# A change to a kernel

A Trainium2 kernel in raw Bass. Each change is traced through the code before it is run; then its result is given, and at the end why.

## The kernel

This version passes the check below. Parts that the changes do not touch are left out, as marked.

~~~python
import math
from contextlib import ExitStack
import concourse.bass as bass
from concourse import mybir
F32 = mybir.dt.float32
BF16 = mybir.dt.bfloat16
I32 = mybir.dt.int32
ALU = mybir.AluOpType
ACT = mybir.ActivationFunctionType
AX = mybir.AxisListType
P = 128
D = 128
HEADS = 8
# ... lines 14 to 19 left out
PS_BANKS = 8
BANK = 512
GROUP = BANK // P
def ceil_div(a, b):
    return -(-a // b)
# ... lines 25 to 29 left out
    def __init__(self, handle):
        self.handle, self.value = handle, 0
    def up(self):
        self.value += 1
        return self.handle
def build(nc, x_in, src_in, dst_in, attr_in, ew_in, dist_in, W0, b0, W1, b1, W2, b2,
          G1, c1, G2, c2, Wq, bq, Wk, bk, Wv, bv, Wo, bo, lam, Wl, bl, Wr, out):
    N = x_in.shape[0]
    E = src_in.shape[0]
    NB = ceil_div(N, P)
    NP = NB * P
    LAST = N - (NB - 1) * P
    NT = ceil_div(E, P)
    OVER = NT * P - E
    QUADS = 4
    NS = ceil_div(NT + NB - 1, QUADS * GROUP) * QUADS * GROUP
    SR = ceil_div(NS, P)
    SRW = SR * P
    QS = NS // QUADS
    WHOLE = (NT - 1) * P
    FIELDS = 5
    DST, BEFORE, AFTER, SRC, WEIGHT = range(FIELDS)
    groups = [(lo, min(NB, lo + GROUP)) for lo in range(0, NB, GROUP)]
    NGR = len(groups)
    ctx = ExitStack()
    with ctx:
        def sb(name, shape, dt=F32):
            return ctx.enter_context(nc.sbuf_tensor(name, shape, dt))
# ... lines 58 to 66 stand in the diff
        table = [nc.dram_tensor(f"table{i}", [NP, D], F32).ap() for i in range(2)]
        ident = sb("ident", [P, P])
        iota_f = sb("iota_f", [P, P])
        iota_b = sb("iota_b", [P, P], BF16)
        busy_rows = sb("busy_rows", [P, BANK], BF16)
        X = sb("X", [P, NB, D])
        QV = sb("QV", [P, NB, D])
        ACCW = 3 * 3 * HEADS
        SOFT = 3 * HEADS
        work = sb("work", [P, max(QUADS * NB * ACCW, 2 * NB * D)])
        AGG = work[:, 0:NB * D].rearrange("p (b d) -> p b d", b=NB)
        Y = work[:, NB * D:2 * NB * D].rearrange("p (b d) -> p b d", b=NB)
        soft_acc = work[:, 0:QUADS * NB * ACCW].rearrange("p (q b c) -> p q b c", q=QUADS, b=NB)
        rel_col = sb("rel_col", [P, SRW])
        end_col = sb("end_col", [P, SRW])
        ew_col = sb("ew_col", [P, SRW])
        src_col = sb("src_col", [P, SRW], I32)
# ... lines 84 to 91 stand in the diff
        dis = sb("dis", [P, NB])
        deg = sb("deg", [P, NB])
        inv_cnt = sb("inv_cnt", [P, NB])
        ln_mv = sb("ln_mv", [P, NB, 2])
        ln_rstd = sb("ln_rstd", [P, NB])
        ln_shift = sb("ln_shift", [P, NB])
        step_no = sb("step_no", [P, SR])
        part_no = sb("part_no", [P, 1])
# ... lines 100 to 105 stand in the diff
        SLOTS = 10
        HOTS = 4
        gath = sb("gath", [P, SLOTS, D])
        hot = sb("hot", [P, 2 * HOTS, P])
# ... lines 110 to 121 stand in the diff
        psum = ctx.enter_context(nc.psum_tensor("psum", [P, PS_BANKS, BANK], F32))
        first_last = pool[0:1, 0:2 * NT].bitcast(I32).rearrange("a (k t) -> a k t", k=2)
        DR = max(d for d in range(1, P + 1) if E % d == 0)
        DC = E // DR
# ... lines 126 to 138 left out
        plan_t = hot[0:PLAN * SR, 0, :].bitcast(I32)
        step_rows = work[:, 0:SR * FIELDS * P].bitcast(I32).rearrange("p (s f) -> p s f", s=SR)
        raw_field = step_rows.rearrange("p s (f e) -> p s f e", f=FIELDS)
        ew_f = step_rows.bitcast(F32).rearrange("p s (f e) -> p s f e", f=FIELDS)[:, :, WEIGHT, :]
# ... lines 143 to 152 stand in the diff
        parts = pool[:, 0:SRW * PARTS // 2].bitcast(BF16).rearrange("p (s k) -> p s k", k=PARTS)
        rest = pool[:, SRW * 2:SRW * 3]
# ... lines 155 to 164 left out
        for lo in range(0, NS, BY_VECTOR + BY_SCALAR):
# ... lines 166 to 169 left out
        DEG_HALVES = sum(len(b) > 0 for _, b in DEG_ROUNDS)
        tr = pool[:, 0:4 * BANK].rearrange("p (k n) -> p k n", k=4)
        stage = pool[:, 4 * BANK:8 * BANK].rearrange("p (k n) -> p k n", k=4)
        square = pool[:, 8 * BANK:9 * BANK]
# ... lines 174 to 180 stand in the diff
        def take(n, *shape):
            size = n * math.prod(shape)
# ... lines 183 to 202 left out
        ROUNDS = QS // GROUP
        NG = ROUNDS * QUADS
        B_ATTR, B_QS, B_QD, B_K, B_END, B_SUM = range(6)
        B_LOGIT = (6, 7)
        ON_VECTOR = 2
# ... lines 208 to 216 left out
        def bias_of(name, n):
            return spread(bias[:, BI[name], :].rearrange("p (a d) -> p a d", a=1), 1, n)
        def col_bc(col, lo, hi):
            return spread(col[:, lo:hi].rearrange("p (b a) -> p b a", a=1), 2, D)
# ... lines 221 to 228 left out
        lam_made = sem("lam_made")
        ends_loaded = sem("ends_loaded")
# ... lines 231 to 236 stand in the diff
        offsets_made = sem("offsets_made")
        offsets_turned = sem("offsets_turned")
        offsets_spread = sem("offsets_spread")
        plan_made = sem("plan_made")
        tile_idx_made = sem("tile_idx_made")
# ... lines 242 to 254 left out
        cols_made = sem("cols_made")
# ... lines 256 to 273 left out
        pass_sems = [sem(f"pass_{k}") for k in ("hot", "multiplied", "freed", "added")]
        class Norm:
            def __init__(self, nth):
                self.var, self.root, self.shift, self.normed = norm_sems
                self.before = nth * NGR
        class Dense:
            def __init__(self, nth):
# ... lines 281 to 304 stand in the diff
        runs_clear = sem("runs_clear")
        rel_here = [sem(f"rel_here{i}") for i in range(3)]
# ... lines 307 to 311 left out
        qsrc_turned = sem("qsrc_turned")
# ... lines 313 to 332 left out
        m_scaled = sem("m_scaled")
        num_scaled = sem("num_scaled")
# ... lines 335 to 341 stand in the diff
        out_stored = sem("out_stored")
        def group_steps(g):
            first = (g % QUADS) * QS + (g // QUADS) * GROUP
            return range(first, first + GROUP)
        def load_plan(kind, which, first, n, top, reason):
            return nc.values_load_multi_w_load_instructions(
                plan_reg[which:which + 1, first:first + n], engines=[kind], min_val=0, max_val=top,
                skip_runtime_bounds_check_because=reason)[1]
# ... lines 350 to 355 stand in the diff
                         allow_slow_non_contiguous=True).then_inc(ends_loaded, 16)
            sp.dma_start(first_last[:, 1, 0:NT - 1], flat_row[:, P - 1:WHOLE:P],
                         allow_slow_non_contiguous=True).then_inc(ends_loaded, 16)
            sp.dma_start(first_last[:, 1, NT - 1:NT], flat_row[:, E - 1:E]).then_inc(ends_loaded, 16)
            fields = edge_tiles.rearrange("t (f e) -> t f e", f=FIELDS)
            for field, flat in ((DST, dst_in), (SRC, src_in), (WEIGHT, ew_in.bitcast(I32))):
# ... lines 362 to 364 left out
                sp.dma_start(fields[NT - 1:NT, field, skip:P],
                             flat[E - P + skip:E].rearrange("(t e) -> t e", t=1)).then_inc(tiles_written, 16)
            before, after = fields[:, BEFORE, :], fields[:, AFTER, :]
            sp.dma_start(before[1:NT - 1, :], dst_in[P - 1:WHOLE - 1].rearrange("(t e) -> t e", e=P)).then_inc(tiles_written, 16)
            sp.dma_start(before[0:1, 1:P], dst_in[0:P - 1].rearrange("(t e) -> t e", t=1)).then_inc(tiles_written, 16)
            sp.dma_start(before[NT - 1:NT, :], dst_in[E - P - 1:E - 1].rearrange("(t e) -> t e", t=1)).then_inc(tiles_written, 16)
# ... lines 371 to 376 stand in the diff
            sp.dma_start(before[0:1, 0:1], minus_row[:, 0:1]).then_inc(tiles_written, 16)
            sp.dma_start(after[NT - 1:NT, P - 1:P], minus_row[:, 0:1]).then_inc(tiles_written, 16)
# ... lines 379 to 385 left out
            sp.dma_start(plan_reg[:, :], plan_rows[:, 0:NS]).then_inc(plan_loaded, 16)
            sp.wait_ge(masks_made, 1)
# ... lines 388 to 393 stand in the diff
            sp.dma_start(att_tiles[0:NT - 1, :], att_flat[0:WHOLE].rearrange("(t e) -> t e", e=P)).then_inc(att_tiled, 16)
            sp.dma_start(att_tiles[NT - 1:NT, :], att_flat[E - P:E].rearrange("(t e) -> t e", t=1)).then_inc(att_tiled, 16)
            sp.wait_ge(att_rows_here, 16 * SR)
            sp.dma_start(step_masks[2].rearrange("(s p) e -> p s e", p=P), att_rows).then_inc(att_masks_stored, 16)
            def store(dest, source, ready, before, which):
                for g, (lo, hi) in enumerate(groups):
                    sp.wait_ge(ready, before + g + 1)
                    sp.dma_start(dest[lo * P:hi * P, :].rearrange("(b p) d -> p b d", p=P),
                                 source[:, lo:hi, :]).then_inc(stored[which], 16)
# ... lines 403 to 410 stand in the diff
                whole = min(hi, NB - 1)
                if whole > lo:
# ... lines 413 to 457 left out
        def gpsimd(gp):
# ... lines 459 to 478 left out
            for i in range(SR):
                gp.indirect_dma_start(
                    out=step_rows[:, i, :], out_offset=None, in_=edge_tiles[:, :],
                    in_offset=bass.IndirectOffsetOnAxis(ap=tile_idx[:, i:i + 1], axis=0),
# ... lines 483 to 489 left out
            for i in range(SR):
                gp.indirect_dma_start(
                    out=att_rows[:, i, :], out_offset=None, in_=att_tiles[:, :],
                    in_offset=bass.IndirectOffsetOnAxis(ap=tile_idx[:, i:i + 1], axis=0),
                    bounds_check=NT - 1, oob_is_err=False).then_inc(att_rows_here, 16)
# ... lines 495 to 501 stand in the diff
            gp.wait_ge(norm_att.shift, norm_att.before + NGR)
            gp.memset(work[:, NB * D:], 0.0).then_inc(work_clear, 1)
            gp.wait_ge(q_dense.turned, q_dense.before + NGR)
            gp.wait_ge(norm_att.normed, norm_att.before + NGR)
# ... lines 506 to 511 stand in the diff
                    if n >= SLOTS:
                        gp.wait_ge(qsrc_turned, n - SLOTS + 1)
                    gp.indirect_dma_start(
                        out=q_src[:, n % SLOTS, :], out_offset=None, in_=table[0][:, :],
                        in_offset=bass.IndirectOffsetOnAxis(ap=src_col[:, s:s + 1], axis=0),
                        bounds_check=NP - 1, oob_is_err=False).then_inc(qsrc_here[n % SLOTS], 16)
            for q in range(QUADS):
                gp.wait_ge(m_scaled, q + 1)
                gp.tensor_tensor(soft_acc[:, q, :, 2 * SOFT:3 * SOFT], soft_acc[:, q, :, 2 * SOFT:3 * SOFT],
                                 soft_acc[:, q, :, 0:SOFT], ALU.mult).then_inc(num_scaled, 1)
            gathers(gp, 5, table[1], passes[4])
        def gathers(gp, which, source, steps):
# ... lines 524 to 536 stand in the diff
            for name in ("off", "dgap"):
                for lo in range(0, NT, BANK):
                    hi = min(NT, lo + BANK)
# ... lines 540 to 546 stand in the diff
            pe.wait_ge(masks_made, 1)
            for n, (arr, dest, lo, hi) in enumerate(COLS):
                if n >= 4:
                    pe.wait_ge(cols_made, n - 3)
                for i in range(lo, hi):
                    ins = pe.transpose(psum[:, n % 4, (i - lo) * P:(i - lo + 1) * P], arr[:, i, :], ident[:, :])
# ... lines 553 to 570 left out
            for n, (k, lo, hi) in enumerate(DEG_TURNS):
                if k > 0 and lo == 0:
                    pe.wait_ge(deg_t_made, n)
                    for i in range(SR):
                        ins = pe.matmul(psum[:, 2, 0:NB], deg_t[:, i, :], block_hot[:, i, :], start=(i == 0), stop=(i == SR - 1))
                    ins.then_inc(deg_summed, 1)
                for i in range(lo, hi):
                    ins = pe.transpose(psum[:, lo // GROUP, (i - lo) * P:(i - lo + 1) * P], deg_of[:, k, i * P:(i + 1) * P],
# ... lines 579 to 581 left out
            for i in range(SR):
                ins = pe.matmul(psum[:, 3, 0:NB], deg_t[:, i, :], block_hot[:, i, :], start=(i == 0), stop=(i == SR - 1))
            ins.then_inc(deg_summed, 1)
            pe.wait_ge(weights_loaded, WEIGHTS_LOADED)
            pe.wait_ge(dis_made, 1)
            for k, name in enumerate(["Wq", "Wk", "Wv", "Wo", "Wl", "Wr"]):
                if k >= 1:
# ... lines 589 to 611 stand in the diff
                given(g)
                for k, source in enumerate(sources):
                    if g >= 2:
                        pe.wait_ge(d.copied, d.before + (g - 2) * K + k + 1)
# ... lines 616 to 625 stand in the diff
                elif g == 0 and d.before:
                    pe.wait_ge(d.drained, d.before)
                for i in range(hi - lo):
                    for k, w in enumerate(names):
# ... lines 630 to 642 stand in the diff
                if g >= 1:
                    pe.wait_ge(attr_copied, g)
                for j in range(GROUP):
                    n = g * GROUP + j
# ... lines 647 to 689 left out
            def ends_sum(c):
# ... lines 691 to 697 left out
                for q in range(QUADS):
                    ins = pe.matmul(psum[:, B_SUM, q * ACCW:(q + 1) * ACCW].rearrange("p (k c) -> p k c", k=3),
# ... lines 700 to 706 left out
            for g in range(NG + 2 * QUADS + 2):
# ... lines 708 to 712 left out
                if g < NG:
                    logits(g)
                if 0 <= c < NG:
                    ends_sum(c)
# ... lines 717 to 723 stand in the diff
            for g in range(NGR):
                norm_root(act, norm_x, g)
            act.wait_ge(iota_b_made, 1)
            act.wait_ge(cols_made, len(COLS))
            for n, (_, by_scalar) in enumerate(DEG_ROUNDS):
# ... lines 729 to 733 left out
                for i, s in enumerate(by_scalar):
                    act.activation(hot_b[:, first + i, :], iota_b[:, :], ACT.Abs, scale=-1.0,
                                   bias=rel_col[:, s:s + 1]).then_inc(scalar_order.up(), 1)
# ... lines 737 to 739 left out
            for g in range(NGR):
                normalise(act, norm_x, AGG, g)
            act.wait_ge(deg_clamped, 1)
            act.activation(dis[:, :], dis[:, :], ACT.Sqrt).then_inc(deg_root, 1)
            for k, name in enumerate(["Wq", "Wk", "Wv", "Wo", "Wl", "Wr"]):
# ... lines 745 to 751 stand in the diff
                    normalise(act, norm_gin, AGG, g - 1)
            normalise(act, norm_gin, AGG, NGR - 1)
            dense_copies(act, gin_1, 1, ACT.Copy)
# ... lines 755 to 767 left out
            def again(g):
                lo, hi = groups[g]
                for b in range(lo, hi):
                    ins = act.activation(AGG[:, b, :], X[:, b, :], ACT.Relu, bias=ln_shift[:, b:b + 1], scale=ln_rstd[:, b:b + 1])
# ... lines 772 to 791 left out
        def normalise(act, norm, dest, g):
            lo, hi = groups[g]
            act.wait_ge(norm.shift, norm.before + g + 1)
# ... lines 795 to 801 stand in the diff
                for k in range(K):
                    act.wait_ge(d.turned, d.before + g * K + k + 1)
# ... lines 804 to 810 stand in the diff
                    copy(g + 1)
                if after:
                    after(g)
        def attention_scalar(act):
            def block_rows(g):
                blocks = load_blocks(mybir.EngineType.Activation, group_steps(g)[0], GROUP)
# ... lines 817 to 865 left out
            for g in range(NG + 2 * QUADS + 2):
# ... lines 867 to 875 left out
                part_round, part = divmod(g - 1, QUADS)
                if 1 <= part_round <= ROUNDS and part in (1, 2):
                    softmax_exp(part_round - 1, part)
        def vector(v):
            own = vector_order
            def settle():
                v.wait_ge(own.handle, own.value)
            v.wait_ge(iotas_made, 3)
            v.tensor_scalar(ident[:, :], iota_f[:, :], part_no[:, 0:1], None, ALU.is_equal).then_inc(ident_made, 1)
            v.tensor_copy(iota_b[:, :], iota_f[:, :]).then_inc(iota_b_made, 1)
            v.memset(busy_rows[:, :], 1.0)
            v.memset(ones_row[:, :], 1.0)
            v.memset(minus_row[:, :], -1).then_inc(minus_made, 1)
            v.memset(X[:, NB - 1, :], 0.0).then_inc(x_tail_clear, 1)
            v.memset(lam_row, 0.0).then_inc(own.up(), 1)
            settle()
            v.wait_ge(weights_loaded, WEIGHTS_LOADED)
            v.tensor_scalar(lam_row, lam_row, lam_col[0:DR, 0:1], None, ALU.add).then_inc(lam_made, 1)
# ... lines 894 to 934 stand in the diff
                v.wait_ge(gin_2.drained, gin_2.before + g + 1)
                v.tensor_tensor(X[:, lo:hi, :], X[:, lo:hi, :], AGG[:, lo:hi, :], ALU.add).then_inc(own.up(), 1)
                norm_feed(v, norm_att, g)
            for g, (lo, hi) in enumerate(groups):
                v.wait_ge(q_dense.multiplied, q_dense.before + g + 1)
                v.tensor_tensor(QV[:, lo:hi, :], product_of(g), bias_of("bq", hi - lo), ALU.add).then_inc(q_dense.drained, 1)
            attention_vector(v)
            join_vector(v, own, settle)
            for g, (lo, hi) in enumerate(groups):
                v.wait_ge(v_dense.multiplied, v_dense.before + g + 1)
                v.tensor_tensor(QV[:, lo:hi, :], product_of(g), bias_of("bv", hi - lo), ALU.add).then_inc(v_dense.drained, 1)
                v.wait_ge(v_dense.drained, v_dense.before + g + 1)
                for b in range(lo, hi):
                    by_head = QV[:, b, :].rearrange("p (h d) -> p h d", h=HEADS)
                    ins = v.tensor_tensor(by_head, by_head,
                                          spread(score[:, b, :].rearrange("p (h a) -> p h a", a=1), 2, HEAD_DIM), ALU.mult)
                ins.then_inc(v_weighted, 1)
            for g, (lo, hi) in enumerate(groups):
# ... lines 953 to 955 left out
                v.tensor_tensor(st, product_of(g), bias_of("bo", n), ALU.add).then_inc(o_dense.drained, 1)
                v.wait_ge(o_dense.drained, o_dense.before + g + 1)
                v.scalar_tensor_tensor(st, st, SLOPE, st, ALU.mult, ALU.max).then_inc(own.up(), 1)
                settle()
                v.tensor_tensor(X[:, lo:hi, :], X[:, lo:hi, :], st, ALU.add).then_inc(own.up(), 1)
# ... lines 961 to 972 stand in the diff
                st = stage[:, g % 4, 0:n * P].rearrange("p (b d) -> p b d", b=n)
                v.wait_ge(square_root, g + 1)
                v.reciprocal(nrm[:, lo:hi], nrm[:, lo:hi]).then_inc(own.up(), 1)
                settle()
# ... lines 977 to 990 stand in the diff
                v.tensor_tensor(sq, st, st, ALU.mult).then_inc(own.up(), 1)
                settle()
                v.tensor_reduce(nrm[:, lo:hi], sq, AX.X, ALU.add).then_inc(own.up(), 1)
                settle()
# ... lines 995 to 1001 stand in the diff
        def plan_vector(v, own, settle):
# ... lines 1003 to 1038 left out
            settle()
            v.tensor_scalar(tile_of[:, :], tile_of[:, :], -1.0, None, ALU.add).then_inc(own.up(), 1)
# ... lines 1041 to 1046 stand in the diff
            v.wait_ge(plan_turned, 1)
            v.tensor_copy(plan_t[:, :], psum[0:PLAN * SR, 4, 0:P]).then_inc(plan_t_made, 1)
        def step_rows_vector(v, own, settle):
            v.wait_ge(step_rows_here, 16 * SR)
# ... lines 1051 to 1056 stand in the diff
            settle()
            v.tensor_scalar(rel, rel, -1.0, float(P), ALU.max, ALU.min).then_inc(own.up(), 1)
            settle()
            v.tensor_scalar(valid, rel, 0.0, None, ALU.is_ge).then_inc(own.up(), 1)
# ... lines 1061 to 1142 left out
        def norm_begin(v, norm, g):
            lo, hi = groups[g]
            for b in range(lo, hi):
                ins = v.bn_stats(ln_stat[:, b, :], X[:, b, :])
            ins.then_inc(vector_order.up(), 1)
            v.wait_ge(vector_order.handle, vector_order.value)
            for b in range(lo, hi):
                ins = v.bn_aggr(ln_mv[:, b, :], ln_stat[:, b, :])
# ... lines 1151 to 1160 left out
        def norm_feed(v, norm, g):
            v.wait_ge(vector_order.handle, vector_order.value)
            norm_begin(v, norm, g)
            if g >= 1:
# ... lines 1165 to 1189 stand in the diff
                if g >= 2:
                    v.wait_ge(qdst_expanded, GROUP * (g - 1))
                v.tensor_scalar(expand[:, g % 2, :], rel_all[:, g % 3, :].bitcast(BF16), part_no[:, 0:1], None,
                                ALU.is_equal).then_inc(expanded, 1)
# ... lines 1194 to 1206 left out
            def settle(value):
                v.wait_ge(own.handle, value)
# ... lines 1209 to 1342 left out
        args.append(nc.dram_tensor(name, a.shape, mybir.dt.from_np(a.dtype), kind="ExternalInput").ap())
    out = nc.dram_tensor("out", arrays["x"].shape, F32, kind="ExternalOutput").ap()
    build(nc, *args, out)
    result = run_bass_kernel_spmd(nc, [arrays], core_ids=[0])
    return result.results[0]["out"]
~~~

## The check

Each version is built for the chip and then run in the instruction-level simulator with its race detector on. The run must end, and the outputs must be finite and agree with the reference within bounds. A version can fail by a data race, a semaphore race, a deadlock, NaN or inf, wrong values, a read of memory that it has not written, or a refusal by the build. The simulator fills memory that was never written with NaN and refuses most reads of bytes that still belong to an earlier tile. The race detector takes semaphore waits and drains, with what follows from them, as order. Queue order serves between TensorE's matmuls and transposes, except in the row-tile case below; on another engine it does not order a compute instruction's write after an earlier compute instruction's read, whatever the distance. It also counts as data races, when nothing orders them, two engines on one PSUM bank and 32-partition quadrant, reads included; two matmuls from different row tiles of one tiling mode into one bank and quadrant; and two Pool instructions in which different Q7 cores both read or both write the same 16 partitions, the cores being counted from each operand's start partition. A wait on an engine's compute instruction covers its earlier compute instructions. Most reads of SBUF or PSUM bytes last written under another tensor's name are refused, padding included.

## Change 1, to the kernel above

~~~diff
--- before.py
+++ after.py
@@ -58,9 +58,12 @@
         def sem(name):
             return ctx.enter_context(nc.semaphore(name))
         edge_tiles = nc.dram_tensor("edge_tiles", [NT, FIELDS * P], I32).ap()
-        PLAN = 2
+        PLAN = 3
+        PS = NT + NB - 1
         plan_rows = nc.dram_tensor("plan_rows", [PLAN, SRW], I32).ap()
         rel_rows = nc.dram_tensor("rel_rows", [SRW, P], BF16).ap()
+        src_steps = nc.dram_tensor("src_steps", [P, SRW], I32).ap()
+        src_tiles = nc.dram_tensor("src_tiles", [P, SRW], I32).ap()
         att_flat = nc.dram_tensor("att_flat", [E], F32).ap()
         att_tiles = nc.dram_tensor("att_tiles", [NT, P], F32).ap()
         step_masks = nc.dram_tensor("step_masks", [3, SRW, P], F32).ap()
@@ -84,8 +87,9 @@
         plan_reg = sb("plan_reg", [PLAN, NS], I32)
         weights = sb("weights", [P, 11, P])
         WI = {n: i for i, n in enumerate(["W0", "W1", "W2", "G1", "G2", "Wq", "Wk", "Wv", "Wo", "Wl", "Wr"])}
-        bias = sb("bias", [P, 9, P])
-        BI = {n: i for i, n in enumerate(["b0", "b1", "b2", "c1", "c2", "bq", "bv", "bo", "bl"])}
+        bias = sb("bias", [P, 7, P])
+        BI = {n: i for i, n in enumerate(["b2", "c1", "c2", "bq", "bv", "bo", "bl"])}
+        gcn_bias = sb("gcn_bias", [P, 2])
         bk_col = sb("bk_col", [P, 1])
         lam_col = sb("lam_col", [P, 1])
         head_sum = sb("head_sum", [P, 3, 32])
@@ -100,6 +104,7 @@
         tile_of = sb("tile_of", [P, SR])
         block_of = sb("block_of", [P, SR])
         tile_idx = sb("tile_idx", [P, SR], I32)
+        tile_slot = sb("tile_slot", [P, SR], I32)
         plan_cols = sb("plan_cols", [P, PLAN, SR])
         base_of = sb("base_of", [P, SR])
         forced = sb("forced", [P, SR])
@@ -110,12 +115,13 @@
         ones_row = hot[0:1, 1, :]
         minus_row = hot[0:1, 2, :].bitcast(I32)
         BATCH = 4
-        FREE = 8
+        FREE = 4
         RING = 64
         HOT_RING = 16
         AHEAD = 6
         SUM_BANKS = PS_BANKS - 1
-        KEEP_BUSY = 3
+        KEEP_BUSY = 2
+        NBATCH = RING // BATCH
         ln_stat = hot[:, HOTS:, :].rearrange("p a b -> p (a b)")[:, 0:NB * 6].rearrange("p (b k) -> p b k", k=6)
         NX = 15880
         pool = sb("pool", [P, NX])
@@ -143,10 +149,13 @@
         def rows_f(k):
             return pool[:, k * SRW:(k + 1) * SRW].rearrange("p (s e) -> p s e", s=SR)
         rel, valid, start, endr, lmask, srcf, tmp = (rows_f(k) for k in range(7))
+        step_src = pool[:, 7 * SRW:8 * SRW].bitcast(I32)
+        tile_src = Y.rearrange("p b d -> p (b d)")[:, 0:SRW].rearrange("p (s e) -> p s e", s=SR)
+        tile_src_i = tile_src.bitcast(I32)
         att_rows = rows_f(8)
         rel_b = pool[:, 9 * SRW:9 * SRW + SRW // 2].bitcast(BF16).rearrange("p (s e) -> p s e", s=SR)
         COLS = [(arr, dest, lo, min(SR, lo + GROUP))
-                for arr, dest in ((rel, rel_col), (ew_f, ew_col), (srcf, src_col), (endr, end_col))
+                for arr, dest in ((rel, rel_col), (ew_f, ew_col), (tile_src, src_col), (endr, end_col), (srcf, step_src))
                 for lo in range(0, SR, GROUP)]
         PARTS = 4
         PER = BANK // PARTS
@@ -174,7 +183,7 @@
         nrm = ln_shift
         gath_ring = pool[:, 9 * BANK:9 * BANK + RING * D].rearrange("p (k d) -> p k d", k=RING)
         hot_ring = pool[:, 9 * BANK + RING * D:9 * BANK + (RING + HOT_RING) * D].rearrange("p (k d) -> p k d", k=HOT_RING)
-        assert 9 * BANK + (RING + HOT_RING) * D <= NX and NS % RING == 0 and RING % FREE == 0
+        assert 9 * BANK + (RING + HOT_RING) * D <= NX and RING >= NB + FREE and RING & (RING - 1) == 0
         q_src = gath
         SLOT2 = 8
         used = [0]
@@ -231,6 +240,10 @@
         tiles_written = sem("tiles_written")
         x_loaded = sem("x_loaded")
         weights_loaded = sem("weights_loaded")
+        src_loaded = sem("src_loaded")
+        src_kept = sem("src_kept")
+        src_steps_here = sem("src_steps_here")
+        src_tiles_here = sem("src_tiles_here")
         WEIGHTS_LOADED = 16 * (11 + 9 + 2)
         TILES_WRITTEN = 16 * (6 + 5 + 2 + (1 if OVER else 0))
         dist_loaded = sem("dist_loaded")
@@ -281,24 +294,35 @@
                 self.turned, self.copied, self.multiplied, self.drained = dense_sems
                 self.before = nth * NGR
         class Pass:
-            def __init__(self, nth):
+            def __init__(self, nth, tail_banks):
                 self.hot, self.multiplied, self.freed, self.added = pass_sems
-                self.before = nth * NS
+                self.nth, self.before, self.tail_banks = nth, nth * PS, tail_banks
             def product(self, s):
-                t = self.before + s
-                if t % FREE == FREE - 1:
-                    return self.freed, t // FREE + 1
-                return self.multiplied, t - t // FREE + 1
+                freed = self.nth * (PS // FREE) + (s + 1) // FREE
+                if s % FREE == FREE - 1:
+                    return self.freed, freed
+                return self.multiplied, self.before + s + 1 - freed
+            def slot_free(self, t):
+                steps = t + FREE - 1 - RING + NB - 1 + 1
+                return self.nth * (PS // FREE) + ceil_div(steps, FREE) if steps > 0 else 0
+            def bank(self, s):
+                return s % SUM_BANKS if s < NT else self.tail_banks[(s - NT) % len(self.tail_banks)]
+            def lead(self, s):
+                return (SUM_BANKS if s < NT else len(self.tail_banks)) - 1
+            def group_added(self, g):
+                return self.before + NT + groups[g][1] - 1
         norm_x, norm_gin, norm_att, norm_sage = (Norm(i) for i in range(4))
         gcn = [Dense(i) for i in range(3)]
         gin_1, gin_2, q_dense, v_dense, o_dense, sage_dense = (Dense(3 + i) for i in range(6))
-        passes = [Pass(i) for i in range(5)]
-        batch_here = [sem(f"batch_here{i}") for i in range(RING // BATCH)]
-        def batch_value(nth, s):
-            return 16 * BATCH * (nth * (NS // RING) + s // RING + 1)
+        passes = [Pass(i, (7, 6, 2, 3)) for i in range(4)] + [Pass(4, (7, 6))]
+        batch_here = [sem(f"batch_here{i}") for i in range(NBATCH)]
+        def batch_value(nth, t):
+            of_sem = t // BATCH % NBATCH
+            def tiles_to(end):
+                return sum(min(BATCH, NT - lo) for lo in range(of_sem * BATCH, end, RING))
+            return 16 * (nth * tiles_to(NT) + tiles_to(t + 1))
         qsrc_here = [sem(f"qsrc_here{i}") for i in range(SLOTS)]
         gcn_started = sem("gcn_started")
-        gcn_biased = sem("gcn_biased")
         stored = [sem(f"stored{i}") for i in range(6)]
         work_clear = sem("work_clear")
         soft_clear = sem("soft_clear")
@@ -335,7 +359,6 @@
         score_made = sem("score_made")
         norm_v_normed = sem("norm_v_normed")
         v_weighted = sem("v_weighted")
-        mean_made = sem("mean_made")
         squares_made = sem("squares_made")
         square_root = sem("square_root")
         result_made = sem("result_made")
@@ -350,6 +373,8 @@
         def load_blocks(kind, first, n):
             return load_plan(kind, 0, first, n, NB - 1, "the plan takes the smaller of the block and the last block")
         REGS = 16
+        STAGE_AT = 6
+        DRAIN_AT = 12
         def sync(sp):
             flat_row = dst_in.rearrange("(a e) -> a e", a=1)
             sp.dma_start(first_last[:, 0, 0:NT], flat_row[:, 0:WHOLE + 1:P],
@@ -371,6 +396,14 @@
             sp.dma_start(after[0:NT - 1, :], dst_in[1:WHOLE + 1].rearrange("(t e) -> t e", e=P)).then_inc(tiles_written, 16)
             sp.dma_start(after[NT - 1:NT, 0:P - 1],
                          dst_in[E - P + 1:E].rearrange("(t e) -> t e", t=1)).then_inc(tiles_written, 16)
+            full = (NT - 1) // P
+            sp.dma_start(tile_src_i[:, 0:full, :],
+                         src_in[0:full * P * P].rearrange("(s p e) -> p s e", p=P, e=P)).then_inc(src_loaded, 16)
+            sp.dma_start(tile_src_i[0:NT - 1 - full * P, full, :],
+                         src_in[full * P * P:WHOLE].rearrange("(p e) -> p e", e=P)).then_inc(src_loaded, 16)
+            last = NT - 1 - full * P
+            sp.dma_start(tile_src_i[last:last + 1, full, :],
+                         src_in[E - P:E].rearrange("(p e) -> p e", p=1)).then_inc(src_loaded, 16)
             sp.wait_ge(minus_made, 1)
             if OVER:
                 sp.dma_start(fields[NT - 1:NT, DST, 0:OVER], minus_row[:, 0:OVER]).then_inc(tiles_written, 16)
@@ -388,6 +421,9 @@
             for k, arr in enumerate((lmask, start)):
                 sp.dma_start(step_masks[k].rearrange("(s p) e -> p s e", p=P), arr).then_inc(masks_stored, 16)
             sp.dma_start(rel_rows.rearrange("(s p) e -> p s e", p=P), rel_b).then_inc(masks_stored, 16)
+            sp.wait_ge(cols_made, len(COLS))
+            sp.dma_start(src_steps, step_src).then_inc(src_kept, 16)
+            sp.dma_start(src_tiles, src_col[:, :]).then_inc(src_kept, 16)
             sp.wait_ge(pow_made, 1)
             sp.dma_start(att_flat.rearrange("(p c) -> p c", p=DR), dist_sb).then_inc(pow_stored, 16)
             sp.wait_ge(pow_stored, 16)
@@ -403,8 +439,13 @@
             for layer in range(3):
                 store(table[layer % 2], Y, gcn[layer].drained, gcn[layer].before, layer)
             store(table[1], AGG, norm_gin.normed, norm_gin.before, 3)
+            sp.wait_ge(src_kept, 32)
+            sp.wait_ge(passes[3].added, passes[3].before + PS)
+            sp.dma_start(src_col[:, :], src_steps).then_inc(src_steps_here, 16)
             store(table[0], QV, q_dense.drained, q_dense.before, 4)
             attention_sync(sp)
+            sp.wait_ge(qsrc_turned, NG * GROUP)
+            sp.dma_start(src_col[:, :], src_tiles).then_inc(src_tiles_here, 16)
             store(table[1], Y, norm_sage.normed, norm_sage.before, 5)
             for g, (lo, hi) in enumerate(groups):
                 sp.wait_ge(result_made, g + 1)
@@ -495,7 +536,7 @@
             for layer in range(3):
                 for g, (lo, hi) in enumerate(groups):
                     gp.wait_ge(gcn[layer].drained, gcn[layer].before + g + 1)
-                    gp.tensor_copy(AGG[:, lo:hi, :], Y[:, lo:hi, :]).then_inc(gcn_started, 1)
+                    gp.tensor_tensor(AGG[:, lo:hi, :], Y[:, lo:hi, :], col_bc(dis, lo, hi), ALU.mult).then_inc(gcn_started, 1)
                 gathers(gp, layer, table[layer % 2], passes[layer])
             gathers(gp, 3, table[1], passes[3])
             gp.wait_ge(gin_2.multiplied, gin_2.before + NGR)
@@ -506,6 +547,7 @@
             gp.memset(work[:, NB * D // 2:NB * D], 0.0).then_inc(soft_clear, 1)
             gp.wait_ge(stored[4], 16 * NGR)
             gp.wait_ge(runs_clear, 3)
+            gp.wait_ge(src_steps_here, 16)
             for g in range(NG):
                 for j, s in enumerate(group_steps(g)):
                     n = g * GROUP + j
@@ -524,13 +566,16 @@
             gp.wait_ge(stored[which], 16 * NGR)
             if which == 0:
                 gp.wait_ge(att_masks_stored, 16)
-            for s in range(NS):
-                if s % FREE == 0 and s >= RING:
-                    gp.wait_ge(steps.freed, (steps.before + s - RING) // FREE + 1)
+                gp.wait_ge(src_kept, 32)
+            if which == 5:
+                gp.wait_ge(src_tiles_here, 16)
+            for t in range(NT):
+                if t % FREE == 0 and t >= RING - NB:
+                    gp.wait_ge(steps.freed, steps.slot_free(t))
                 gp.indirect_dma_start(
-                    out=gath_ring[:, s % RING, :], out_offset=None, in_=source[:, :],
-                    in_offset=bass.IndirectOffsetOnAxis(ap=src_col[:, s:s + 1], axis=0)
-                    ).then_inc(batch_here[s % RING // BATCH], 16)
+                    out=gath_ring[:, t % RING, :], out_offset=None, in_=source[:, :],
+                    in_offset=bass.IndirectOffsetOnAxis(ap=src_col[:, t:t + 1], axis=0)
+                    ).then_inc(batch_here[t // BATCH % NBATCH], 16)
         def tensor(pe):
             pe.wait_ge(offsets_made, 1)
             bank = 0
@@ -540,7 +585,7 @@
                     pe.matmul(psum[:, bank, 0:hi - lo], ones_row[:, 0:P], row[name][:, lo:hi], start=True,
                               stop=True).then_inc(offsets_turned, 1)
                     bank += 1
-            pe.wait_ge(plan_made, 2)
+            pe.wait_ge(plan_made, PLAN)
             pe.wait_ge(ident_made, 1)
             pe.transpose(psum[0:PLAN * SR, 4, 0:P], plan_cols[:, :, :].rearrange("p k s -> p (k s)"),
                          ident[:, :]).then_inc(plan_turned, 1)
@@ -589,23 +634,24 @@
                     pe.wait_ge(w_t_made, k)
                 pe.transpose(psum[:, k % 4, 0:P], weights[:, WI[name], :], ident[:, :]).then_inc(w_turned, 1)
             pe.wait_ge(w_t_made, 6)
-            for layer, w in enumerate(("W0", "W1", "W2")):
-                if layer == 0:
-                    dense(pe, gcn[0], [AGG], [w], lambda g: pe.wait_ge(norm_x.normed, norm_x.before + g + 1))
-                else:
-                    dense(pe, gcn[layer], [AGG], [w], lambda g, layer=layer: pe.wait_ge(gcn_biased, NGR * (layer - 1) + g + 1))
-                products(pe, passes[layer])
-            products(pe, passes[3])
-            dense(pe, gin_1, [AGG], ["G1"], lambda g: pe.wait_ge(passes[3].added, passes[3].before + NS))
+            def complete(steps):
+                return lambda g: pe.wait_ge(steps.added, steps.group_added(g))
+            dense(pe, gcn[0], [AGG], ["W0"], lambda g: pe.wait_ge(norm_x.normed, norm_x.before + g + 1))
+            products(pe, passes[0], dense_stages(pe, gcn[1], [AGG], ["W1"], complete(passes[0])))
+            products(pe, passes[1], dense_stages(pe, gcn[2], [AGG], ["W2"], complete(passes[1])))
+            products(pe, passes[2])
+            products(pe, passes[3], dense_stages(pe, gin_1, [AGG], ["G1"], complete(passes[3])))
             dense(pe, gin_2, [Y], ["G2"], lambda g: pe.wait_ge(gin_1.drained, gin_1.before + g + 1))
             dense(pe, q_dense, [AGG], ["Wq"], lambda g: pe.wait_ge(norm_att.normed, norm_att.before + g + 1))
             attention_tensor(pe)
             pe.wait_ge(score_made, 1)
             dense(pe, v_dense, [AGG], ["Wv"], lambda g: pe.wait_ge(norm_v_normed, g + 1))
             dense(pe, o_dense, [QV], ["Wo"], lambda g: pe.wait_ge(v_weighted, g + 1))
-            products(pe, passes[4])
-            dense(pe, sage_dense, [AGG, Y], ["Wl", "Wr"], lambda g: pe.wait_ge(mean_made, g + 1))
+            products(pe, passes[4], dense_stages(pe, sage_dense, [AGG, Y], ["Wl", "Wr"], complete(passes[4])))
         def dense(pe, d, sources, names, given):
+            for stage_of in dense_stages(pe, d, sources, names, given):
+                stage_of()
+        def dense_stages(pe, d, sources, names, given):
             K = len(sources)
             def turn(g):
                 lo, hi = groups[g]
@@ -616,10 +662,8 @@
                     for i in range(hi - lo):
                         ins = pe.transpose(psum[:, 2 * k + g % 2, i * P:(i + 1) * P], source[:, lo + i, :], ident[:, :])
                     ins.then_inc(d.turned, 1)
-            turn(0)
-            for g, (lo, hi) in enumerate(groups):
-                if g + 1 < NGR:
-                    turn(g + 1)
+            def multiply(g):
+                lo, hi = groups[g]
                 pe.wait_ge(d.copied, d.before + (g + 1) * K)
                 if g >= 2:
                     pe.wait_ge(d.drained, d.before + g - 1)
@@ -630,13 +674,28 @@
                         ins = pe.matmul(psum[:, 4 + g % 2, i * P:(i + 1) * P], tr[:, 2 * k + g % 2, i * P:(i + 1) * P],
                                         weights[:, WI[w], :], start=(k == 0), stop=(k == K - 1))
                 ins.then_inc(d.multiplied, 1)
-        def products(pe, steps):
-            for s in range(NS):
-                for _ in range(KEEP_BUSY):
-                    pe.matmul(psum[:, SUM_BANKS, :], iota_b[:, :], busy_rows[:, :], start=True, stop=True)
+            def stage_at(k):
+                if k < NGR:
+                    turn(k)
+                if k >= 1:
+                    multiply(k - 1)
+            return [lambda k=k: stage_at(k) for k in range(NGR + 1)]
+        def products(pe, steps, then=()):
+            then = list(then)
+            for s in range(PS):
+                if s % REGS == 0:
+                    slots = load_plan(mybir.EngineType.PE, 2, s, REGS, RING - 1, "the plan takes the tile modulo RING")
+                if s < NT:
+                    for _ in range(KEEP_BUSY):
+                        pe.matmul(psum[:, SUM_BANKS, :], iota_b[:, :], busy_rows[:, :], start=True, stop=True)
                 pe.wait_ge(steps.hot, steps.before + s + 1)
-                pe.matmul(psum[:, s % SUM_BANKS, 0:D], hot_ring[:, s % HOT_RING, :], gath_ring[:, s % RING, :], start=True,
+                pe.matmul(psum[:, steps.bank(s), 0:D], hot_ring[:, s % HOT_RING, :],
+                          gath_ring[:, bass.ds(slots[s % REGS], 1), :].rearrange("p a d -> p (a d)"), start=True,
                           stop=True).then_inc(steps.product(s)[0], 1)
+                if then and s >= NT + STAGE_AT and (s - NT - STAGE_AT) % GROUP == 0:
+                    then.pop(0)()
+            for stage_of in then:
+                stage_of()
         def attention_tensor(pe):
             def turn_group(g):
                 two = g % 2
@@ -717,7 +776,9 @@
         def scalar(act):
             for name, w in dict(W0=W0, W1=W1, W2=W2, G1=G1, G2=G2, Wq=Wq, Wk=Wk, Wv=Wv, Wo=Wo, Wl=Wl, Wr=Wr).items():
                 act.dma_start(weights[:, WI[name], :], w).then_inc(weights_loaded, 16)
-            for name, b in dict(b0=b0, b1=b1, b2=b2, c1=c1, c2=c2, bq=bq, bv=bv, bo=bo, bl=bl).items():
+            for k, b in enumerate((b0, b1)):
+                act.dma_start(gcn_bias[:, k:k + 1], b.rearrange("(d a) -> d a", a=1)).then_inc(weights_loaded, 16)
+            for name, b in dict(b2=b2, c1=c1, c2=c2, bq=bq, bv=bv, bo=bo, bl=bl).items():
                 act.dma_start(bias[:, BI[name], :], spread(b.rearrange("(a d) -> a d", a=1), 0, P)).then_inc(weights_loaded, 16)
             act.dma_start(lam_col[:, :], spread(lam.rearrange("(a d) -> a d", a=1), 0, P)).then_inc(weights_loaded, 16)
             act.dma_start(bk_col[:, :], bk.rearrange("(d a) -> d a", a=1)).then_inc(weights_loaded, 16)
@@ -745,7 +806,8 @@
                 act.wait_ge(w_turned, k + 1)
                 act.activation(weights[:, WI[name], :], psum[:, k % 4, 0:P], ACT.Copy).then_inc(w_t_made, 1)
             for layer in range(3):
-                dense_copies(act, gcn[layer], 1, ACT.Copy if layer == 0 else ACT.Relu)
+                dense_copies(act, gcn[layer], 1, ACT.Copy if layer == 0 else ACT.Relu,
+                             bias=gcn_bias[:, layer - 1:layer] if layer else 0.0)
             for g in range(NGR):
                 norm_root(act, norm_gin, g)
                 if g >= 1:
@@ -795,7 +857,7 @@
             for b in range(lo, hi):
                 ins = act.activation(dest[:, b, :], X[:, b, :], ACT.Relu, bias=ln_shift[:, b:b + 1], scale=ln_rstd[:, b:b + 1])
             ins.then_inc(norm.normed, 1)
-        def dense_copies(act, d, K, func, after=None):
+        def dense_copies(act, d, K, func, after=None, bias=0.0):
             def copy(g):
                 lo, hi = groups[g]
                 n = hi - lo
@@ -804,7 +866,7 @@
                     if g >= 2 and k == 0:
                         act.wait_ge(d.multiplied, d.before + g - 1)
                     b = 2 * k + g % 2
-                    act.activation(tr[:, b, 0:n * P], psum[:, b, 0:n * P], func).then_inc(d.copied, 1)
+                    act.activation(tr[:, b, 0:n * P], psum[:, b, 0:n * P], func, bias=bias).then_inc(d.copied, 1)
             copy(0)
             for g in range(NGR):
                 if g + 1 < NGR:
@@ -894,41 +956,34 @@
             plan_vector(v, own, settle)
             step_rows_vector(v, own, settle)
             degrees_vector(v, own, settle)
-            for layer in range(3):
-                def bias_add(g):
-                    lo, hi = groups[g]
-                    if g == 0:
-                        v.wait_ge(passes[layer - 1].added, passes[layer - 1].before + NS)
-                    for i in range(lo, hi):
-                        ins = v.scalar_tensor_tensor(AGG[:, i, :], AGG[:, i, :], dis[:, i:i + 1], bias[:, BI[f"b{layer - 1}"], :],
-                                                     ALU.mult, ALU.add)
-                    ins.then_inc(gcn_biased, 1)
-                if layer > 0:
-                    bias_add(0)
-                    bias_add(1)
-                for g, (lo, hi) in enumerate(groups):
-                    if layer > 0 and g + 2 < NGR:
-                        bias_add(g + 2)
-                    v.wait_ge(gcn[layer].multiplied, gcn[layer].before + g + 1)
-                    v.tensor_tensor(Y[:, lo:hi, :], product_of(g), col_bc(dis, lo, hi), ALU.mult).then_inc(gcn[layer].drained, 1)
-                v.wait_ge(gcn_started, NGR * (layer + 1))
-                v.wait_ge(gcn[layer].multiplied, gcn[layer].before + NGR)
-                sums(v, layer, passes[layer], True)
-            v.wait_ge(passes[2].added, passes[2].before + NS)
-            for g, (lo, hi) in enumerate(groups):
-                for i in range(lo, hi):
-                    ins = v.scalar_tensor_tensor(AGG[:, i, :], AGG[:, i, :], dis[:, i:i + 1], bias[:, BI["b2"], :], ALU.mult, ALU.add)
-                ins.then_inc(own.up(), 1)
+            def gcn_drain(layer, g):
+                lo, hi = groups[g]
+                v.wait_ge(gcn[layer].multiplied, gcn[layer].before + g + 1)
+                v.tensor_tensor(Y[:, lo:hi, :], product_of(g), col_bc(dis, lo, hi), ALU.mult).then_inc(gcn[layer].drained, 1)
+            def gcn_out(g):
+                lo, hi = groups[g]
+                v.wait_ge(passes[2].added, passes[2].group_added(g))
+                v.tensor_tensor(AGG[:, lo:hi, :], AGG[:, lo:hi, :], bias_of("b2", hi - lo), ALU.add).then_inc(own.up(), 1)
                 settle()
                 v.scalar_tensor_tensor(X[:, lo:hi, :], AGG[:, lo:hi, :], 0.0, X[:, lo:hi, :], ALU.max,
                                        ALU.add).then_inc(own.up(), 1)
                 norm_feed(v, norm_gin, g)
+            def gin_drain(g):
+                lo, hi = groups[g]
+                v.wait_ge(gin_1.multiplied, gin_1.before + g + 1)
+                v.tensor_tensor(Y[:, lo:hi, :], product_of(g), bias_of("c1", hi - lo), ALU.add).then_inc(gin_1.drained, 1)
+            for g in range(NGR):
+                gcn_drain(0, g)
+            for layer in range(3):
+                v.wait_ge(gcn_started, NGR * (layer + 1))
+                v.wait_ge(gcn[layer].multiplied, gcn[layer].before + NGR)
+                if layer < 2:
+                    sums(v, passes[layer], ew_col, dis, DRAIN_AT, lambda g, layer=layer: gcn_drain(layer + 1, g))
+                else:
+                    sums(v, passes[layer], ew_col, dis, STAGE_AT, gcn_out)
             v.wait_ge(stored[3], 16 * NGR)
             v.wait_ge(norm_gin.normed, norm_gin.before + NGR)
-            sums(v, 3, passes[3], True)
-            for g, (lo, hi) in enumerate(groups):
-                v.wait_ge(gin_1.multiplied, gin_1.before + g + 1)
-                v.tensor_tensor(Y[:, lo:hi, :], product_of(g), bias_of("c1", hi - lo), ALU.add).then_inc(gin_1.drained, 1)
+            sums(v, passes[3], ew_col, None, DRAIN_AT, gin_drain)
             for g, (lo, hi) in enumerate(groups):
                 v.wait_ge(gin_2.multiplied, gin_2.before + g + 1)
                 v.tensor_tensor(AGG[:, lo:hi, :], product_of(g), bias_of("c2", hi - lo), ALU.add).then_inc(gin_2.drained, 1)
@@ -961,12 +1016,6 @@
                 norm_feed(v, norm_sage, g)
             v.memset(AGG, 0.0).then_inc(own.up(), 1)
             settle()
-            sums(v, 4, passes[4], False)
-            def mean(g):
-                lo, hi = groups[g]
-                if g == 0:
-                    v.wait_ge(passes[4].added, passes[4].before + NS)
-                v.tensor_tensor(AGG[:, lo:hi, :], AGG[:, lo:hi, :], col_bc(inv_cnt, lo, hi), ALU.mult).then_inc(mean_made, 1)
             def result(g):
                 lo, hi = groups[g]
                 n = hi - lo
@@ -977,14 +1026,11 @@
                 v.tensor_tensor(st, st, col_bc(nrm, lo, hi), ALU.mult).then_inc(own.up(), 1)
                 settle()
                 v.tensor_tensor(X[:, lo:hi, :], X[:, lo:hi, :], st, ALU.add).then_inc(result_made, 1)
-            mean(0)
-            mean(1)
-            for g, (lo, hi) in enumerate(groups):
+            def sage_drain(g):
+                lo, hi = groups[g]
                 n = hi - lo
                 st = stage[:, g % 4, 0:n * P].rearrange("p (b d) -> p b d", b=n)
                 sq = square[:, 0:n * P].rearrange("p (b d) -> p b d", b=n)
-                if g + 2 < NGR:
-                    mean(g + 2)
                 v.wait_ge(sage_dense.multiplied, sage_dense.before + g + 1)
                 v.tensor_tensor(st, product_of(g), bias_of("bl", n), ALU.add).then_inc(sage_dense.drained, 1)
                 v.wait_ge(sage_dense.drained, sage_dense.before + g + 1)
@@ -995,7 +1041,9 @@
                 v.tensor_scalar(nrm[:, lo:hi], nrm[:, lo:hi], NORM_EPS * NORM_EPS, None, ALU.max).then_inc(squares_made, 1)
                 if g > 0:
                     result(g - 1)
-            result(NGR - 1)
+                if g == NGR - 1:
+                    result(g)
+            sums(v, passes[4], None, inv_cnt, DRAIN_AT, sage_drain)
         def product_of(g):
             lo, hi = groups[g]
             return psum[:, 4 + g % 2, 0:(hi - lo) * P].rearrange("p (b d) -> p b d", d=D)
@@ -1041,6 +1089,10 @@
             v.tensor_tensor(block_of[:, :], block_of[:, :], step_no[:, :], ALU.add).then_inc(own.up(), 1)
             settle()
             v.tensor_copy(tile_idx[:, :], tile_of[:, :]).then_inc(tile_idx_made, 1)
+            v.wait_ge(tile_idx_made, 1)
+            v.tensor_scalar(tile_slot[:, :], tile_idx[:, :], RING - 1, None, ALU.bitwise_and).then_inc(own.up(), 1)
+            settle()
+            v.tensor_copy(plan_cols[:, 2, :], tile_slot[:, :]).then_inc(plan_made, 1)
             v.tensor_scalar(plan_cols[:, 0, :], block_of[:, :], float(NB - 1), None, ALU.min).then_inc(plan_made, 1)
             v.tensor_scalar(plan_cols[:, 1, :], tile_of[:, :], float(P), float(E - P), ALU.mult, ALU.min).then_inc(plan_made, 1)
             v.tensor_scalar(base_of[:, :], block_of[:, :], float(P), None, ALU.mult).then_inc(own.up(), 1)
@@ -1051,6 +1103,8 @@
             settle()
             v.tensor_copy(tmp, raw_field[:, :, DST, :]).then_inc(own.up(), 1)
             v.tensor_copy(srcf, raw_field[:, :, SRC, :]).then_inc(own.up(), 1)
+            v.wait_ge(src_loaded, 48)
+            v.tensor_copy(tile_src, tile_src_i).then_inc(own.up(), 1)
             settle()
             for i in range(SR):
                 v.tensor_scalar(rel[:, i, :], tmp[:, i, :], base_of[:, i:i + 1], None, ALU.subtract).then_inc(own.up(), 1)
@@ -1165,25 +1219,35 @@
                 norm_end(v, norm, g - 1)
             if g == NGR - 1:
                 norm_end(v, norm, g)
-        def sums(v, nth, steps, weighted):
+        def sums(v, steps, weight, scale, then_at, then):
             v.wait_ge(plan_loaded, 16)
-            for s in range(NS + AHEAD):
-                if s < NS:
-                    if s % BATCH == 0:
-                        v.wait_ge(batch_here[s % RING // BATCH], batch_value(nth, s))
+            added, groups_done = 0, 0
+            for s in range(PS + SUM_BANKS):
+                while added < PS and (s >= PS or added < s - steps.lead(s)):
+                    if added % REGS == 0:
+                        blocks = load_blocks(mybir.EngineType.DVE, added, REGS)
+                    v.wait_ge(*steps.product(added))
+                    if added >= 1:
+                        v.wait_ge(steps.added, steps.before + added)
+                    into = AGG[:, bass.ds(blocks[added % REGS], 1), :]
+                    part = psum[:, steps.bank(added), 0:D].rearrange("p (a d) -> p a d", a=1)
+                    if scale is None:
+                        v.tensor_tensor(into, into, part, ALU.add).then_inc(steps.added, 1)
+                    else:
+                        v.scalar_tensor_tensor(into, part, scale[:, bass.ds(blocks[added % REGS], 1)], into, ALU.mult,
+                                               ALU.add).then_inc(steps.added, 1)
+                    added += 1
+                if s < PS:
+                    if s < NT and s % BATCH == 0:
+                        v.wait_ge(batch_here[s // BATCH % NBATCH], batch_value(steps.nth, s))
                     v.tensor_scalar(hot_ring[:, s % HOT_RING, :], iota_f[:, :], rel_col[:, s:s + 1],
-                                    ew_col[:, s:s + 1] if weighted else None, ALU.is_equal,
-                                    ALU.mult if weighted else ALU.bypass).then_inc(steps.hot, 1)
-                a = s - AHEAD
-                if a >= 0:
-                    if a % REGS == 0:
-                        blocks = load_blocks(mybir.EngineType.DVE, a, REGS)
-                    v.wait_ge(*steps.product(a))
-                    if a >= 1:
-                        v.wait_ge(steps.added, steps.before + a)
-                    into = AGG[:, bass.ds(blocks[a % REGS], 1), :]
-                    v.tensor_tensor(into, into, psum[:, a % SUM_BANKS, 0:D].rearrange("p (a d) -> p a d", a=1),
-                                    ALU.add).then_inc(steps.added, 1)
+                                    weight[:, s:s + 1] if weight is not None else None, ALU.is_equal,
+                                    ALU.mult if weight is not None else ALU.bypass).then_inc(steps.hot, 1)
+                    if s >= NT + then_at and (s - NT - then_at) % GROUP == 0:
+                        then(groups_done)
+                        groups_done += 1
+            for g in range(groups_done, NGR):
+                then(g)
         def attention_vector(v):
             def expand_one_hot(g):
                 v.wait_ge(rel_here[g % 3], 16 * (g // 3 + 1))
~~~

### Trace

1. The diff, hunk by hunk.
- PLAN 2→3, PS = NT+NB-1, two DRAM tables for source columns.
- `bias` 9→7 rows, new `gcn_bias` [P,2], new `tile_slot`.
- FREE 8→4, KEEP_BUSY 3→2, NBATCH = 16.
- `step_src` in pool, `tile_src` in the Y part of work, COLS gains a fifth family.
- Ring assertion reworded; four new semaphores.
- Pass: new counts, `slot_free`, `bank`, `lead`, `group_added`; tail banks (7,6,2,3), or (7,6) for pass 4.
- Sync queue: loads of `tile_src_i`, saves and swaps of `src_col`.
- Pool: AGG start is now Y times `dis`; gathers run over NT tiles.
- PE: dense split into stages, products take a register slot and may run stages in the tail.
- ScalarE: Relu with a bias column.
- VectorE: drains run inside `sums`; the adds apply the scale; `plan_cols` gets a third row.

2. Plan count. `pe.wait_ge(plan_made, PLAN)` needs 3. VectorE now increments `plan_made` for columns 2, 0 and 1, which makes 3. `tile_slot` is tile & 63, written and settled before its copy. PS runs in chunks of 16, and NS is a multiple of 16 at or above PS, so `load_plan` stays inside `plan_reg`. This closes.

3. Product counts. Step 3 of pass 0: freed = 0+4//4 = 1, waited on `freed`. Step 4: freed = 5//4 = 1, multiplied = 0+4+1-1 = 4; steps 0, 1, 2 and 4 do give 4. Each pass contributes PS//4 to `freed`, which is the base used by `nth`. Each target is met only by the PE's in-order increments. Closed by arithmetic.

4. Ring reuse. Tile t=64 overwrites slot 0. `slot_free(64)` asks for 64+3-64+NB = NB+3 steps, rounded up to fours. The last step that can use tile 3 is 3+NB-1, the step numbered NB+2, so NB+3 steps cover it. Tiles of one batch share a semaphore, and VectorE waits for the whole batch: 16*4 for t=0..3, then 128 for t=64..67. Reuse needs earlier products, which follow `hot`, which follows the earlier batch wait. Closed.

5. Source columns. `tile_src_i` gets full blocks, then rows up to NT-2, then the last tile. Does `tensor_copy(tile_src, tile_src_i)` read rows past the last tile? It covers all SRW rows, so unless NT equals SRW or left-out lines fill them, some rows are not written by the printed lines. The int32 view of a NaN pattern converts to a finite number, perhaps a large finite number, and columns at or above NT are not gathered, since `for t in range(NT)`. The initial contents depend on left-out lines; this remains a lesser doubt. The later swaps wait on `passes[3].added` and on `qsrc_turned`, and the gathers wait on `src_tiles_here`.

6. Stage deadlock. PE runs turn(0) after product NT+6, needing NT+3 adds. VectorE before hot NT+7 adds through NT+3. turn(1) and multiply(0) come after product NT+10, needing NT+7 adds; before hot NT+11 VectorE has added through NT+7. Its first `then` at NT+12 waits for multiply(0), which needs only those. In pass 2, `gcn_out(0)` at NT+6 needs NT+3 adds; adds through NT+2 are issued. No cycle.

7. Dense banks against tail banks. Turns use 0 and 1, multiplies 4 and 5; the tail uses 7, 6, 2, 3. Main-step adds on 0, 1, 4 and 5 precede the `complete` wait. Pass 4 turns use 0 to 3, and its tail uses 7 and 6. Closed.

8. Bank change from main to tail. With lead 3, before hot NT+1 VectorE has added only through NT-3. Product NT+1 goes to bank 6. Is a main step on bank 6 still unread? It is if NT-2 or NT-1 is 6 modulo 7; likewise product NT+2 on bank 2 if (NT-1)%7 is 2. NT is not printed, so this depends on the size.

9. Bank 7 across passes. Formerly bank 7 (`SUM_BANKS`) took only the busy matmuls and nobody read it. Now tail steps with (s-NT)%4 == 0 land there and VectorE reads them. The busy matmuls run for s < NT and come before `pe.wait_ge(steps.hot, ...)`. What separates one pass's tail reads from the next pass's first busy matmul?
 Passes 0, 1, 3 and 4: the stages' last turn waits `group_added(NGR-1)` = before+NT+NB-1, all PS adds, so PE has seen every read.
 Pass 2: `products(pe, passes[2])` has no stages and `products(pe, passes[3], ...)` follows at once. The code between is only `load_plan`, a register load from `plan_reg`, then `pe.matmul(psum[:, SUM_BANKS, :], iota_b..., busy_rows...)`.

10. Following the end of pass 2. The last hot, PS-1, is issued after adds through PS-5. Adds PS-4..PS-1 remain; four successive tail steps over four banks always include one on bank 7. PE finishes product PS-1 after hot PS-1 and issues two busy matmuls over all of bank 7 with no wait on `added`. The pass 3 hot wait comes after them. VectorE may meanwhile have `gcn_out` work to do before those adds, which widens the gap. Nothing orders the VectorE read of bank 7 before the PE write. The Trainium skill's PSUM page says TensorE writing and VectorE reading one bank × quadrant together is a collision, unarbitrated. The overwritten product would also give wrong sums.

11. Remaining places. Pool's `tensor_tensor` takes SBUF operands only, and each group waits on `drained`, which follows that group's turn. `gcn_bias` is counted in 11+9+2 loads: 2+7 biases. The Relu bias is a [P,1] column indexed by output feature, matching the transposed tile.

12. Forecast: the unordered access in step 10 occurs at any size with NB at least 5 and on every schedule lacks an ordering wait; steps 5 and 8 depend on sizes. The expected first report is a race on PSUM bank 7 between pass 2's last adds and pass 3's busy matmuls, or a bank race at the tail.

Verdict before the run: it fails with a data race (chance of passing: 7 in 100).

### Result

The version read memory that it had not written, or went out of bounds.

~~~text
RuntimeError: Attempt to read data for sbuf tensor work (id: 12) accessed memory that's partially uninitialized
~~~

## Trying a fix

Step 5 found it: `v.tensor_copy(tile_src, tile_src_i)` reads all SRW columns of `work`, while three loads fill only NT tiles. Padding must be written before the partial block's loads. The unordered bank 7 of step 10 also needs order, and step 8's bank change and the PE's plan load may need it.

~~~diff
--- before.py
+++ after.py
@@ -309,5 +309,5 @@
                 return s % SUM_BANKS if s < NT else self.tail_banks[(s - NT) % len(self.tail_banks)]
             def lead(self, s):
-                return (SUM_BANKS if s < NT else len(self.tail_banks)) - 1
+                return SUM_BANKS - 1 if s < NT else min(s - NT, len(self.tail_banks) - 1)
             def group_added(self, g):
                 return self.before + NT + groups[g][1] - 1
@@ -400,4 +400,5 @@
             sp.dma_start(tile_src_i[:, 0:full, :],
                          src_in[0:full * P * P].rearrange("(s p e) -> p s e", p=P, e=P)).then_inc(src_loaded, 16)
+            sp.wait_ge(minus_made, 1)
             sp.dma_start(tile_src_i[0:NT - 1 - full * P, full, :],
                          src_in[full * P * P:WHOLE].rearrange("(p e) -> p e", e=P)).then_inc(src_loaded, 16)
@@ -683,4 +684,7 @@
         def products(pe, steps, then=()):
             then = list(then)
+            pe.wait_ge(plan_loaded, 16)
+            if steps.before:
+                pe.wait_ge(steps.added, steps.before)
             for s in range(PS):
                 if s % REGS == 0:
@@ -948,4 +952,5 @@
             v.memset(busy_rows[:, :], 1.0)
             v.memset(ones_row[:, :], 1.0)
+            v.memset(tile_src_i[:, (NT - 1) // P:, :], 0)
             v.memset(minus_row[:, :], -1).then_inc(minus_made, 1)
             v.memset(X[:, NB - 1, :], 0.0).then_inc(x_tail_clear, 1)
~~~

The memset precedes `minus_made`, which the two partial-block loads now await, so every column is written before the copy and the transposes. The pass-start wait orders bank 7 and needs only adds that VectorE finishes without the next pass. The shorter lead reads main-step banks before the tail reuses them. The risk is a left-out early user of `work` in the cleared columns, or a further hidden race; a pass is somewhat likelier than not. Chance of passing: 66 in 100.

The patched version passed the check.

The run confirms that the patched version meets no unwritten read; it was not run on a chip. The `memset` cures that fault; it changes only padding that no gather uses, so for this fault the results on a chip would be the same without it. No run tested the shorter lead or the wait on `plan_loaded` alone. The last guesses that no left-out line already orders the PE's plan load. The lead of 0 at step `NT` orders more than bank 7 needs there.

## Why change 1 failed

The check's rule on unwritten memory decides: a read counts whether or not its result is used. Before the change, the source columns came from `srcf`, copied from the gathered `step_rows`, and no partly loaded view was read.

From the code, a chip would not be harmed: any int32 pattern converts to a finite float, and the stray rows become `src_col` columns at or above `NT`, which no pass gathers.

The trace in hindsight. Step 5 reached the place and asked the right question. It then answered only for the values, "large finite number", and called the read "a lesser doubt", although the check refuses a `tensor_copy`'s read of unwritten memory. The printed extents of the three loads against the full view in the copy showed the gap.

Step 12 then ranked a later event first: the copy runs in `step_rows_vector`, before any pass.

Step 9's "nobody read it" is too wide: it fits the passes, but `B_LOGIT = (6, 7)` gives bank 7 to the attention's logits too. The bank 7 gap of steps 9 and 10 stands on the code, and the patched version closes it with `pe.wait_ge(steps.added, steps.before)`. No run showed that race. The bank change of step 8 depends on `NT`, which is not printed. The patched version closes it with the shorter lead.

To carry over. When a staging view is filled by partial transfers and then copied whole, compare the written partitions and blocks with those the copy reads. A finite or unused result does not excuse an unwritten read under this check.
